# A change to a kernel

A Trainium2 kernel in raw Bass. Each change is traced through the code before it is run; then its result is given, and at the end why.

## The inputs

From the reference program:

~~~python
kernel_name = 'mk_gps_d1_gnn_r8_ab5e6f'
~~~

The reference program's inputs, by name, type and shape:

~~~text
x: float32 [1250, 512]
src: int32 [40000]
dst: int32 [40000]
L0_gnn_W1: float32 [512, 256]
L0_gnn_b1: float32 [256]
L0_gnn_W2: float32 [256, 128]
L0_gnn_b2: float32 [128]
L0_gnn_W3: float32 [128, 128]
L0_gnn_b3: float32 [128]
L0_gnn_W4: float32 [512, 512]
L0_gnn_b4: float32 [512]
L0_mix_base_centers: float32 [8, 16, 64]
L0_mix_center_deltas: float32 [8, 16, 64]
L0_mix_log_scales: float32 [8, 16]
L0_mix_log_amps: float32 [8, 16]
L0_mix_movement_scale_param: float32 [1]
L0_mix_temperature: float32 [1]
L0_mix_qkv_w: float32 [1536, 512]
L0_mix_out_w: float32 [512, 512]
L0_ffn_Wg: float32 [512, 8]
L0_ffn_W1: float32 [8, 512, 256]
L0_ffn_b1: float32 [8, 256]
L0_ffn_W2: float32 [8, 256, 512]
L0_ffn_b2: float32 [8, 512]
L0_ffn_ln_g: float32 [512]
L0_ffn_ln_b: float32 [512]
L0_ffn_out_g: float32 [512]
L0_ffn_out_b: float32 [512]
~~~

## The kernel

This version passes the check below. Parts that the changes do not touch are left out, as marked.

~~~python
from contextlib import ExitStack
import concourse.bass as bass
from concourse import mybir
ALU = mybir.AluOpType
ACT = mybir.ActivationFunctionType
AX = mybir.AxisListType
F32 = mybir.dt.float32
F32R = mybir.dt.float32r
F16 = mybir.dt.float16
I32 = mybir.dt.int32
R = 125
DUO = 2
ROUND = 12582912.0
def tools(nc, ctx, phase):
    def sb(name, shape, dtype=F32):
        return ctx.enter_context(nc.sbuf_tensor(f"{phase}_{name}", shape, dtype))
    def banks(name, count):
        return ctx.enter_context(nc.psum_tensor(f"{phase}_{name}", [128, count, 512], F32))
    def sem(name):
        return ctx.enter_context(nc.semaphore(f"{phase}_{name}"))
    return sb, banks, sem
# ... lines 22 to 31 left out
def adjacency(nc, src, dst, ident, zero_hot, adj, dinv):
    n_nodes = adj.shape[2]
    tiles = n_nodes // R
    groups = src.shape[0] // (DUO * R)
# ... lines 36 to 38 left out
    with ExitStack() as ctx:
        sb, banks, sem = tools(nc, ctx, "adjacency")
# ... lines 41 to 64 left out
        rows = sb("rows", [R, 3, n_nodes])
        degree = sb("degree", [R, tiles])
        root = sb("root", [R, tiles])
        ps = banks("ps", 8)
# ... lines 69 to 99 left out
        def _(pool):
# ... lines 101 to 108 left out
            for b in range(tiles):
                own = rows[:, b % 3, b * R:(b + 1) * R]
                pool.wait_ge(counts_out, b + 1)
                nc.gpsimd.tensor_tensor(own, own, ident[0:R, 0:R], ALU.add).then_inc(loops_in, 1)
        @block.vector
        def _(dve):
# ... lines 115 to 127 left out
            link(nc.vector.tensor_scalar(first_less[:, :, :], group_col[:, :, :], -float(groups), None, ALU.add))
            link(nc.vector.tensor_scalar(last_less[:, :, :], group_col[:, :, :], -1.0, -1.0, ALU.mult, ALU.add))
            link(nc.vector.tensor_scalar(low_end[:, :], low[:, :], -float(R - 1), None, ALU.add))
# ... lines 131 to 136 left out
            for n, col in enumerate((src_col, dst_col)):
# ... lines 138 to 146 left out
            link(nc.vector.tensor_scalar(bounds_f[:, 0:tiles], ps[0:1, 1, 0:tiles], float(groups), float(groups - 1), ALU.add, ALU.min))
            link(nc.vector.tensor_scalar(span_f[:, 0, :], ps[0:1, 1, tiles:2 * tiles], -1.0, None, ALU.mult))
            link(nc.vector.tensor_tensor(span_f[:, 1, :], span_f[:, 0, :], bounds_f[:, 0:tiles], ALU.subtract))
            link(nc.vector.tensor_scalar(span_f[:, 2, :], span_f[:, 1, :], 1.0 / visits, 0.5 - 0.5 / visits, ALU.mult, ALU.add))
            link(nc.vector.tensor_scalar(span_f[:, 3, :], span_f[:, 2, :], ROUND, None, ALU.add))
            link(nc.vector.tensor_scalar(bounds_f[:, tiles:2 * tiles], span_f[:, 3, :], -ROUND, 1.0, ALU.add, ALU.max))
# ... lines 153 to 156 left out
            for b in range(tiles):
# ... lines 158 to 171 left out
                if b >= 1:
                    dve.wait_ge(root_ready, b)
                    nc.vector.reciprocal(dinv[:, b - 1:b], root[:, b - 1:b]).then_inc(dinv_ready, 1)
            dve.wait_ge(root_ready, tiles)
            nc.vector.reciprocal(dinv[:, tiles - 1:tiles], root[:, tiles - 1:tiles]).then_inc(dinv_ready, 1)
        @block.scalar
        def _(act):
            def scale_rows(b):
                act.wait_ge(loops_in, b + 1)
                act.wait_ge(dinv_ready, b + 1)
                nc.scalar.mul(rows[:, b % 3, :], rows[:, b % 3, :], dinv[:, b:b + 1]).then_inc(rows_scaled, 1)
            def blocks_out(b):
                for n, (t0, t1) in enumerate(turn_groups):
# ... lines 185 to 187 left out
            for b in range(tiles):
# ... lines 189 to 193 left out
                nc.scalar.activation(rows[:, b % 3, :].rearrange("p (c n) -> p c n", n=part), count_rows(b),
# ... lines 195 to 203 left out
        def _(pe):
            pe.wait_ge(edge_f, 2)
            for n, edges in enumerate((src_f, dst_f)):
                for q in range(2 * DUO):
                    last = nc.tensor.transpose(ps[0:R, 2 + n, q * rows_in:(q + 1) * rows_in], edges[:, q * R:(q + 1) * R],
                                               ident[0:rows_in, 0:rows_in])
                last.then_inc(edge_turned, 1)
            pe.wait_ge(cand_ready, 2)
            for g in range(2):
                last = nc.tensor.transpose(ps[0:2 * tiles, 0, g * rows_in:(g + 1) * rows_in], candidates[:, g, :],
                                           ident[0:rows_in, 0:rows_in])
            last.then_inc(cand_turned, 1)
            pe.wait_ge(extreme_ready, 1)
            nc.tensor.transpose(ps[0:1, 1, 0:2 * tiles], extreme[:, :], ident[0:2 * tiles, 0:2 * tiles]).then_inc(extreme_turned, 1)
# ... lines 218 to 220 left out
            def turn(b):
                pe.wait_ge(rows_scaled, b + 1)
                for n, (t0, t1) in enumerate(turn_groups):
                    g = 3 * b + n
                    if g >= 2:
                        pe.wait_ge(block_out, g - 1)
                    for t in range(t0, t1):
                        last = nc.tensor.transpose(ps[0:R, 6 + (b + n) % 2, (t - t0) * R:(t - t0 + 1) * R],
                                                   rows[:, b % 3, t * R:(t + 1) * R], ident[0:R, 0:R])
                    last.then_inc(block_turned, 1)
            before = 0
            for b in range(tiles):
                if b >= 2:
                    pe.wait_ge(counts_out, b - 1)
                    turn(b - 2)
                rounds = pe.value_load(bounds[0:1, tiles + b:tiles + b + 1], min_val=1, max_val=groups // visits + 1)
                first = 3 * (b % 2)
                for c, width in enumerate((512, 512, 256)):
# ... lines 239 to 253 left out
            turn(tiles - 2)
            turn(tiles - 1)
def turn_normalised(nc, name, x_tiles, ident, turned_hi, turned_lo, eps, gain=None, offset=None):
    tiles = x_tiles.shape[1]
    width = x_tiles.shape[2]
    blocks = width // 128
    with ExitStack() as ctx:
        sb, banks, sem = tools(nc, ctx, name)
# ... lines 262 to 269 left out
        ps = banks("ps", 2)
# ... lines 271 to 277 left out
        hi_ready = sem("hi_ready")
        lo_ready = sem("lo_ready")
# ... lines 280 to 285 left out
        def _(sp):
            for n, row in enumerate((gain, offset)):
# ... lines 288 to 294 left out
        def _(dve):
            for t in range(tiles):
                if t >= 2:
                    dve.wait_ge(moments_ready, t - 1)
                nc.vector.bn_stats(stats[:, t % 2, :], x_tiles[:, t, :]).then_inc(stats_ready, 1)
# ... lines 300 to 302 left out
            nc.vector.reciprocal(scale[:, :], root[:, :]).then_inc(scale_ready, 1)
            dve.wait_ge(scale_ready, 1)
            for t in range(tiles + 1):
                if t < tiles:
                    if t >= 2:
                        dve.wait_ge(turned, t - 1)
                    nc.vector.tensor_scalar(unit[:, t % 2, :], x_tiles[:, t, :], moments[:, t, 0:1], scale[:, t:t + 1],
                                            ALU.subtract, ALU.mult).then_inc(unit_ready, 1)
                if t >= 1:
                    n = t - 1
                    at = slice(n * R, (n + 1) * R)
                    dve.wait_ge(hi_ready, n + 1)
                    whole = turned_view(n) if gain is None else affine[:, n % 2, :].rearrange("p (k n) -> p k n", n=R)
                    nc.vector.tensor_tensor(turned_lo[:, :, at], whole, turned_hi[:, :, at].bitcast(F32),
                                            ALU.subtract).then_inc(lo_ready, 1)
        @block.scalar
        def _(act):
# ... lines 320 to 322 left out
            for t in range(tiles):
                act.wait_ge(turned, t + 1)
                whole = turned_view(t)
                if gain is not None:
                    act.wait_ge(gains_in, 32)
                    if t >= 2:
                        act.wait_ge(lo_ready, t - 1)
# ... lines 330 to 335 left out
                nc.scalar.copy(turned_hi[:, :, t * R:(t + 1) * R], whole).then_inc(hi_ready, 1)
        @block.tensor
        def _(pe):
            for t in range(tiles):
                pe.wait_ge(unit_ready, t + 1)
                if t >= 2:
                    pe.wait_ge(lo_ready, t - 1)
                for k in range(blocks):
                    last = nc.tensor.transpose(turned_view(t)[:, k, :], unit[:, t % 2, k * 128:(k + 1) * 128],
                                               ident[0:R, 0:R])
# ... lines 346 to 348 left out
def graph_layers(nc, turned_hi, turned_lo, adj, dinv, weights, biases, kept):
    n_nodes = adj.shape[2]
    tiles = n_nodes // R
    chunks = spans(n_nodes, 500)
    sizes = [tuple(w.shape) for w in weights]
    with ExitStack() as ctx:
        sb, banks, sem = tools(nc, ctx, "graph")
# ... lines 356 to 362 left out
        ps = banks("ps", 8)
# ... lines 364 to 373 left out
        def _(sp):
# ... lines 375 to 378 left out
            for b in biases:
                m = b.shape[0] // 128
# ... lines 381 to 384 left out
        def _(dve):
# ... lines 386 to 388 left out
            nc.vector.tensor_tensor(w1_lo[:, :, :], w1[:, :, :], w1_hi[:, :, :].bitcast(F32), ALU.subtract).then_inc(w1_part, 1)
# ... lines 390 to 400 left out
        def _(act):
            act.wait_ge(w_in, 16 * 5)
            done = 0
            for n in range(3):
                _, _, _, out_blocks, first = layers[n]
                for m in range(out_blocks):
                    act.wait_ge(gathered, done + 1)
                    for c, (a, b) in enumerate(chunks):
                        nc.scalar.activation(kept[:, first + m, a:b], ps[:, 3 * (done % 2) + c, 0:b - a], ACT.Relu,
# ... lines 410 to 412 left out
        def _(pe):
            pe.wait_ge(w1_part, 2)
            pe.wait_ge(w_in, 16 * 5)
            rows = 0
            done = 0
            for n in range(3):
                w, depth, source, out_blocks, first = layers[n]
# ... lines 420 to 422 left out
                for t in range(tiles):
                    if rows >= 2:
                        pe.wait_ge(rows_out, rows - 1)
                    to = ps[0:R, 6 + t % 2, 0:wide]
                    at = slice(t * R, (t + 1) * R)
                    for k in range(depth):
                        if n:
                            last = nc.tensor.matmul(to, kept[:, source + k, at], w[:, k, :],
                                                    start=(k == 0), stop=(k == depth - 1))
                        else:
                            nc.tensor.matmul(to, turned_hi[:, k, at], w1_hi[:, k, :], start=(k == 0), stop=False)
                            nc.tensor.matmul(to, turned_hi[:, k, at], w1_lo[:, k, :], start=False, stop=False)
                            last = nc.tensor.matmul(to, turned_lo[:, k, at], w1_hi[:, k, :],
                                                    start=False, stop=(k == depth - 1))
                    last.then_inc(rows_done, 1)
                    rows += 1
                for m in range(out_blocks):
                    if done >= 2:
                        pe.wait_ge(kept_ready, len(chunks) * (done - 1))
                    for t in range(tiles):
                        if m == 0:
                            pe.wait_ge(rows_out, rows - tiles + t + 1)
                        for c, (a, b) in enumerate(chunks):
# ... lines 446 to 450 left out
CODES = 64
def splat_constants(nc, a, ident, center_hi, center_lo, columns, part_mask, head_sum, inv_temp):
    heads, splats, depth = a["base_centers"].shape
    pairs = heads // 2
    with ExitStack() as ctx:
        sb, banks, sem = tools(nc, ctx, "splats")
# ... lines 457 to 480 left out
        ps = banks("ps", 2)
# ... lines 482 to 491 left out
        def _(pool):
# ... lines 493 to 499 left out
            for h in range(2):
# ... lines 501 to 504 left out
                last = nc.gpsimd.memset(head_sum[depth * h:depth * (h + 1), at:at + 3 * splats].bitcast(F32), 1.0)
            last.then_inc(cleared, 1)
        @block.sync
        def _(sp):
            sp.wait_ge(cleared, 1)
            for h in range(2):
                for r in range(3):
                    rows = slice(CODES * h + splats * r, CODES * h + splats * (r + 1))
                    own = slice(depth * h, depth * (h + 1))
                    for to, name in ((base, "base_centers"), (delta, "center_deltas")):
                        sp.dma_start(to[rows, :, own], a[name].rearrange("(p h) s d -> h s p d", h=2)[h]).then_inc(loaded, 16)
                    for to, name in ((log_scale, "log_scales"), (log_amp, "log_amps")):
                        sp.dma_start(to[rows, :], a[name].rearrange("(p h) s -> h s p", h=2)[h],
                                     allow_slow_non_contiguous=True).then_inc(loaded, 16)
            sp.dma_start(move[:, :], a["movement_scale_param"].partition_broadcast(128)).then_inc(loaded, 16)
            sp.dma_start(temp[:, :], a["temperature"].partition_broadcast(R)).then_inc(loaded, 16)
# ... lines 521 to 530 left out
        def _(dve):
# ... lines 532 to 538 left out
            link(nc.vector.tensor_scalar(move_one[:, :], move_exp[:, :], 1.0, None, ALU.add))
            link(nc.vector.reciprocal(move_rec[:, :], move_one[:, :]))
            link(nc.vector.tensor_scalar(move_by[:, :], move_rec[:, :], 0.1, None, ALU.mult))
            link(nc.vector.scalar_tensor_tensor(out=centers[:, :, :], in0=delta[:, :, :], scalar=move_by[:, 0:1],
                                                in1=base[:, :, :], op0=ALU.mult, op1=ALU.add))
            nc.vector.tensor_copy(center_f[:, :, :], centers[:, :, :]).then_inc(centers_ready, 1)
            link(nc.vector.tensor_tensor(squares[:, :, :], centers[:, :, :], centers[:, :, :], ALU.mult))
            link(nc.vector.tensor_reduce(center_sq[:, :], squares[:, :, :], AX.X, ALU.add))
            link(nc.vector.tensor_scalar(clipped[:, :], scales[:, :], 0.0001, 2.0, ALU.max, ALU.min))
            link(nc.vector.tensor_tensor(scale_sq[:, :], clipped[:, :], clipped[:, :], ALU.mult))
            link(nc.vector.tensor_scalar(var_eps[:, :], scale_sq[:, :], 1e-8, None, ALU.add))
            link(nc.vector.reciprocal(inv_var[:, :], var_eps[:, :]))
# ... lines 551 to 559 left out
            link(nc.vector.reciprocal(inv_temp[:, :], temp_max[:, :]))
            dve.wait_ge(halved, 1)
            nc.vector.tensor_tensor(center_lo[:, :, :], center_f[:, :, :], center_hi[:, :, :].bitcast(F32), ALU.subtract)
        @block.tensor
        def _(pe):
            pe.wait_ge(cleared, 2)
            for n in range(3):
                last = nc.tensor.matmul(ps[:, 1, n:n + 1], mask_rows[:, n, :], ident[0:1, 0:1], start=True, stop=True)
            last.then_inc(masks_turned, 1)
            pe.wait_ge(centers_ready, 1)
            for p in range(pairs):
                last = nc.tensor.transpose(ps[:, 0, p * 128:(p + 1) * 128], center_f[:, p, :], ident[:, :])
            last.then_inc(centers_turned, 1)
def attention(nc, a, ident, x_hi, x_lo, attended):
    n_nodes = x_hi.shape[2]
    tiles = n_nodes // R
    pairs = a["base_centers"].shape[0] // 2
    splats = a["base_centers"].shape[1]
    depth = a["base_centers"].shape[2]
    features = x_hi.shape[1] * 128
    blocks = x_hi.shape[1]
    wide = attended.shape[2]
# ... lines 582 to 589 left out
    maxima = [("max", m) for m in range(3 * tiles)] + [("turn", 0)]
# ... lines 591 to 594 left out
    def side_steps(more):
        number = 0
        plan = []
        for h in range(2):
            left = list(prepare) if h == 0 and more else []
            for n in range(slots):
# ... lines 601 to 606 left out
                for _ in range(0 if n < 3 else 2 if n in doubled else 1):
                    if left:
                        steps.append(left.pop(0))
                plan.append([(number + i, kind, index) for i, (kind, index) in enumerate(steps)])
# ... lines 611 to 614 left out
    with ExitStack() as ctx:
        sb, banks, sem = tools(nc, ctx, "attention")
# ... lines 617 to 622 left out
        splat_constants(nc, a, ident, center_hi, center_lo, columns, part_mask, head_sum, inv_temp)
# ... lines 624 to 627 left out
        w_hi = sb("w_hi", [128, 3, blocks, 128], F32R)
        w_lo = sb("w_lo", [128, 3, blocks, 128], F32R)
# ... lines 630 to 641 left out
        v_hi = sb("v_hi", [R, tiles, 2, depth + 1], F32R)
        v_lo = sb("v_lo", [R, tiles, 2, depth + 1], F32R)
        v_next_hi = sb("v_next_hi", [R, tiles, 2, depth], F32R)
        v_next_lo = sb("v_next_lo", [R, tiles, 2, depth], F32R)
# ... lines 646 to 653 left out
        mixed = sb("mixed", [depth + 1, 2, 2 * quarter])
        ps = banks("ps", 8)
# ... lines 656 to 668 left out
        def pair_of_banks(first, rows):
            return ps[0:rows, first:first + 2, 0:quarter]
        def turned_v(at_bank, g):
            t0, t1 = v_groups[g]
            return ps[0:R, at_bank, 0:(t1 - t0) * 128].rearrange("p (t h d) -> p t h d", h=2, d=depth)
# ... lines 674 to 676 left out
        def _(sp):
# ... lines 678 to 685 left out
            def store(p, h, half):
                sp.wait_ge(s["mixed_out"], p * 4 + 2 * h + half + 2)
                sp.dma_start(attended[bass.ds(p * 2 + h, 1), :, 2 * quarter * half:2 * quarter * (half + 1)].rearrange("a d n -> (a d) n"),
# ... lines 689 to 706 left out
        def _(pool):
# ... lines 708 to 717 left out
            def head_v(h):
                nc.gpsimd.tensor_copy(v_hi[:, :, h, 0:depth], v_next_hi[:, :, h, :].bitcast(F32))
                nc.gpsimd.tensor_copy(v_lo[:, :, h, 0:depth], v_next_lo[:, :, h, :].bitcast(F32)).then_inc(s["v_in"], 1)
# ... lines 721 to 735 left out
        def _(dve):
            def write_q(n, h):
                rows = slice(CODES * h, CODES * (h + 1))
                dve.wait_ge(s["weights_parted"], n * 6 + 3)
                nc.vector.scalar_tensor_tensor(out=q_stack[rows, h, 0:n_nodes], in0=weight_hi[rows, 0, :].bitcast(F32),
                                               scalar=part_mask[rows, 0:1], in1=weight_amp[rows, 0, :],
                                               op0=ALU.mult, op1=ALU.add).then_inc(s["q_in"], 1)
# ... lines 743 to 745 left out
            def side(step, first, n, head, in_loop, started):
# ... lines 747 to 753 left out
                if kind == "w":
                    nc.vector.tensor_tensor(w_lo[:, i, :, :], turned_w(held), w_hi[:, i, :, :].bitcast(F32), ALU.subtract).then_inc(s["side_free"], 1)
                elif kind in ("q", "k"):
                    at = n * 6 + (0 if kind == "q" else 3) + i
                    nc.vector.tensor_tensor(side_lo[:, a0:a1], ps[:, held, 0:a1 - a0], side_hi[:, a0:a1].bitcast(F32), ALU.subtract).then_inc(s["side_free"], 1)
                    nc.vector.tensor_copy(square_hi[:, a0:a1], square[:, i % 2, 0:a1 - a0]).then_inc(s["squares_parted"], 1)
                    dve.wait_ge(s["squares_parted"], at + 1)
                    nc.vector.tensor_tensor(square_lo[:, a0:a1], square[:, i % 2, 0:a1 - a0], square_hi[:, a0:a1].bitcast(F32),
                                            ALU.subtract).then_inc(s["squares_ready"], 1)
                elif kind in ("q_dist", "k_dist"):
# ... lines 764 to 770 left out
                    if m == 1:
# ... lines 772 to 774 left out
                        nc.vector.scalar_tensor_tensor(out=k_next[:, a0:a1], in0=weight_hi[:, 1, a0:a1].bitcast(F32),
                                                       scalar=part_mask[:, 1:2], in1=weight_amp[:, 1, a0:a1],
                                                       op0=ALU.mult, op1=ALU.add).then_inc(s["k_next_in"], 1)
                elif kind == "v":
                    nc.vector.tensor_copy(v_rows[:, a0:a1], ps[:, held, 0:a1 - a0]).then_inc(s["side_free"], 1)
                elif kind == "v_turn":
                    t0, t1 = v_groups[i]
                    nc.vector.tensor_tensor(v_next_lo[:, t0:t1, :, :], turned_v(held, i), v_next_hi[:, t0:t1, :, :].bitcast(F32),
                                            ALU.subtract).then_inc(s["side_free"], 1)
                elif kind == "max":
                    t, c = divmod(i, 3)
# ... lines 786 to 791 left out
                elif kind == "turn":
# ... lines 793 to 799 left out
                    nc.vector.tensor_tensor(shift_lo[:, :], shift[:, :], shift_hi[:, :].bitcast(F32), ALU.subtract).then_inc(s["shift_parted"], 1)
            def one_pair(p, more):
                for h in range(2):
                    for n in range(slots):
# ... lines 804 to 810 left out
                        nc.vector.tensor_tensor(prob_lo[:, n % 3, :], prob[:, n % 2, :], prob_hi[:, n % 3, :].bitcast(F32),
                                                ALU.subtract).then_inc(s["prob_lo_ready"], 1)
# ... lines 813 to 819 left out
            for number, (kind, i) in enumerate(opening):
# ... lines 821 to 828 left out
        def _(act):
            def side(step, first, n, in_loop, started):
# ... lines 831 to 836 left out
                if kind == "w":
                    nc.scalar.copy(w_hi[:, i, :, :], turned_w(held)).then_inc(s["side_scaled"], 1)
# ... lines 839 to 853 left out
            def mix_out(p, h, half):
                act.wait_ge(s["mix_step"], (p * 2 + h) * slots + (half + 1) * tiles)
                act.wait_ge(stored[half], (p * 2 + h + 1) * 16)
                nc.scalar.copy(mixed[:, half, :].rearrange("p (a n) -> p a n", a=2), pair_of_banks(6, depth + 1)).then_inc(s["mixed_out"], 1)
# ... lines 858 to 879 left out
            for number, (kind, i) in enumerate(opening):
# ... lines 881 to 885 left out
        def _(pe):
            def side(step, first, n, head, h, in_loop):
# ... lines 888 to 893 left out
                if kind == "w":
                    pe.wait_ge(s["raw_in"], n * 48 + 48)
                    for k in range(blocks):
                        last = nc.tensor.transpose(turned_w(held)[:, k, :], raw[:, i, k * 128:(k + 1) * 128], ident[:, :])
                elif kind in ("q", "k", "v"):
                    m = "qkv".index(kind)
                    for k in range(blocks):
                        for x in (x_hi, x_lo):
                            nc.tensor.matmul(to, w_hi[:, m, k, :], x[:, k, a0:a1], start=(k == 0 and x is x_hi), stop=False)
                        last = nc.tensor.matmul(to, w_lo[:, m, k, :], x_hi[:, k, a0:a1], start=False, stop=(k == blocks - 1))
                elif kind in ("q_dist", "k_dist"):
                    pe.wait_ge(s["own_in"], n + 1)
                    pe.wait_ge(s["squares_ready"], n * 6 + (1 if kind == "q_dist" else 4) + i)
                    products = ((own_hi, side_hi), (own_lo, side_hi), (own_hi, side_lo), (head_sum, square_hi), (head_sum, square_lo))
                    for m, (w, x) in enumerate(products):
                        last = nc.tensor.matmul(to, w[:, :], x[:, a0:a1], start=(m == 0), stop=(m == 4))
                elif kind == "v_turn":
                    t0, t1 = v_groups[i]
                    for t in range(t0, t1):
                        last = nc.tensor.transpose(ps[0:R, held, (t - t0) * 128:(t - t0 + 1) * 128], v_rows[:, t * R:(t + 1) * R], ident[:, :])
                elif kind == "max":
                    t, c = divmod(i, 3)
# ... lines 916 to 922 left out
                elif kind == "turn":
                    pe.wait_ge(s["max_ready"], head + 1)
                    last = nc.tensor.transpose(ps[0:tiles, held, 0:R], row_max[:, :], ident[0:R, 0:R])
# ... lines 926 to 928 left out
            def one_pair(p, more):
                def mix(h, n):
                    half, t = divmod(n, tiles)
# ... lines 932 to 937 left out
                    for m, (v, prb) in enumerate(((v_hi, prob_hi), (v_lo, prob_hi), (v_hi, prob_lo))):
                        if m == 2:
                            pe.wait_ge(s["prob_lo_ready"], at + 1)
                        for c in range(2):
                            last = nc.tensor.matmul(ps[0:depth + 1, 6 + c, 0:quarter], v[:, t, h, :],
                                                    prb[:, n % 3, c * quarter:(c + 1) * quarter],
                                                    start=(t == 0 and m == 0), stop=(t == tiles - 1 and m == 2),
                                                    skip_group_check=True)
                    last.then_inc(s["mix_step"], 1)
                for h in range(2):
                    head = p * 2 + h
                    pe.wait_ge(s["k_in"], p + 1)
                    pe.wait_ge(s["shift_in"], head * 32 + 32)
                    def logits(n):
                        half, t = divmod(n, tiles)
                        if n >= 2 or h == 1:
                            pe.wait_ge(s["prob_ready"], head * slots + n - 1)
                        for c in range(2):
                            at = (2 * half + c) * quarter
                            last = nc.tensor.matmul(ps[0:R, 2 + 2 * (n % 2) + c, 0:quarter], k_stack[:, t * R:(t + 1) * R],
                                                    q_stack[:, h, at:at + quarter], start=True, stop=True)
                        last.then_inc(s["logits_ready"], 1)
                    logits(0)
                    if h == 1:
                        mix(0, slots - 1)
                    for n in range(slots):
                        if n + 1 < slots:
                            logits(n + 1)
                        if n >= 1:
                            mix(h, n - 1)
                        for step in head_steps(h, more)[n]:
                            side(step, first_number(p), p + 1, head + 1, 1 - h, True)
                mix(1, slots - 1)
            pe.wait_ge(s["ready"], 4)
            for number, (kind, i) in enumerate(opening):
                side((number, kind, i), 0, 0, 0, 0, False)
# ... lines 974 to 984 stand in the diff
        w_hi = sb("w_hi", [128, 2, blocks, width], F32R)
        w_lo = sb("w_lo", [128, 2, blocks, width], F32R)
        offset = sb("offset", [R, width])
        heads = sb("heads", [128, 2, n_nodes])
# ... lines 989 to 1002 stand in the diff
                    sp.wait_ge(s["raw_turned"], n - 1)
                sp.dma_start(raw[:, n % 2, :], w[n % blocks * 128:(n % blocks + 1) * 128, :]).then_inc(raw_in[n % 2], 16)
# ... lines 1005 to 1079 stand in the diff
        sb, banks, sem = tools(nc, ctx, name)
        stats = sb("stats", [R, 2, 6])
        moments = sb("moments", [R, tiles, 2])
        root = sb("root", [R, tiles])
        scale = sb("scale", [R, tiles])
        eps_col = sb("eps_col", [R, 1])
        rows = sb("rows", [R, 2, width])
        names = "eps_in rows_in stats_ready moments_ready root_ready scale_ready unit_ready gained shifted finished stored"
        s = {n: sem(n) for n in names.split()}
        block = ctx.enter_context(nc.Block())
        @block.sync
        def _(sp):
            if gain is not None:
                sp.dma_start(rows[:, 0, :], gain.partition_broadcast(R)).then_inc(s["rows_in"], 16)
                sp.dma_start(rows[:, 1, :], offset.partition_broadcast(R)).then_inc(s["rows_in"], 16)
                for t in range(tiles):
                    sp.wait_ge(s["finished"], t + 1)
                    sp.dma_start(out[t * R:(t + 1) * R, :], x_tiles[:, t, :]).then_inc(s["stored"], 16)
                sp.wait_ge(s["stored"], 16 * tiles)
        @block.gpsimd
        def _(pool):
            nc.gpsimd.memset(eps_col[:, :], eps).then_inc(s["eps_in"], 1)
            if gain is not None:
                pool.wait_ge(s["rows_in"], 32)
                for t in range(tiles):
                    pool.wait_ge(s["gained"], t + 1)
                    nc.gpsimd.tensor_tensor(x_tiles[:, t, :], out_tiles[:, t, :], rows[:, 1, :], ALU.add).then_inc(s["shifted"], 1)
        @block.vector
        def _(dve):
            for t in range(tiles):
                if t >= 2:
                    dve.wait_ge(s["moments_ready"], t - 1)
                nc.vector.bn_stats(stats[:, t % 2, :], x_tiles[:, t, :]).then_inc(s["stats_ready"], 1)
                dve.wait_ge(s["stats_ready"], t + 1)
                nc.vector.bn_aggr(moments[:, t, :], stats[:, t % 2, :]).then_inc(s["moments_ready"], 1)
            dve.wait_ge(s["root_ready"], 1)
            nc.vector.reciprocal(scale[:, :], root[:, :]).then_inc(s["scale_ready"], 1)
            dve.wait_ge(s["scale_ready"], 1)
            for t in range(tiles):
                nc.vector.tensor_scalar(out_tiles[:, t, :], x_tiles[:, t, :], moments[:, t, 0:1], scale[:, t:t + 1],
                                        ALU.subtract, ALU.mult).then_inc(s["unit_ready"], 1)
                if gain is not None:
                    dve.wait_ge(s["rows_in"], 32)
                    dve.wait_ge(s["unit_ready"], t + 1)
                    nc.vector.tensor_tensor(out_tiles[:, t, :], out_tiles[:, t, :], rows[:, 0, :], ALU.mult).then_inc(s["gained"], 1)
                    if t >= 1:
                        dve.wait_ge(s["shifted"], t)
                        nc.vector.tensor_tensor(x_tiles[:, t - 1, :], x_tiles[:, t - 1, :], residual[:, t - 1, :], ALU.add).then_inc(s["finished"], 1)
            if gain is not None:
                dve.wait_ge(s["shifted"], tiles)
                nc.vector.tensor_tensor(x_tiles[:, tiles - 1, :], x_tiles[:, tiles - 1, :], residual[:, tiles - 1, :], ALU.add).then_inc(s["finished"], 1)
# ... lines 1131 to 1135 left out
def gate(nc, x_hi, x_lo, w_gate, b2, ident, unit, share, mixed):
    tiles, experts = share.shape[1], share.shape[2]
    width = b2.shape[1]
    blocks = w_gate.shape[0] // 128
    with ExitStack() as ctx:
        sb, banks, sem = tools(nc, ctx, "gate")
        w = sb("w", [128, blocks, experts])
        w_hi = sb("w_hi", [128, blocks, experts], F32R)
        w_lo = sb("w_lo", [128, blocks, experts], F32R)
# ... lines 1145 to 1150 left out
        total = sb("total", [R, tiles])
# ... lines 1152 to 1162 left out
        ps = banks("ps", 5)
# ... lines 1164 to 1179 left out
        def _(dve):
# ... lines 1181 to 1188 left out
            link(nc.vector.tensor_copy(w_hi[:, :, :], w[:, :, :]))
            nc.vector.tensor_tensor(w_lo[:, :, :], w[:, :, :], w_hi[:, :, :].bitcast(F32), ALU.subtract).then_inc(s["parted"], 1)
# ... lines 1191 to 1193 left out
            nc.vector.tensor_tensor(less[:, :, :], logit[:, :, :], along(top_logit[:, :]), ALU.subtract).then_inc(s["less_ready"], 1)
            dve.wait_ge(s["exp_ready"], 1)
            link(nc.vector.tensor_reduce(total[:, :], exps[:, :, :], AX.X, ALU.add))
            link(nc.vector.reciprocal(total_rec[:, :], total[:, :]))
# ... lines 1198 to 1205 left out
            link(nc.vector.tensor_tensor(pair_sum[:, :], best[:, :, 0], best[:, :, 1], ALU.add))
            link(nc.vector.reciprocal(pair_rec[:, :], pair_sum[:, :]))
# ... lines 1208 to 1212 left out
            nc.vector.tensor_tensor(share[:, :, :], weighed[:, 0, :, :], weighed[:, 1, :, :], ALU.add).then_inc(s["shared"], 1)
# ... lines 1214 to 1217 left out
            for t in range(tiles):
                dve.wait_ge(s["biased"], t + 1)
                nc.vector.tensor_tensor(mixed[:, t, :], ps[0:R, 3 + t % 2, :], unit[:, t, :], ALU.add).then_inc(s["bias_out"], 1)
        @block.tensor
        def _(pe):
            pe.wait_ge(s["parted"], 1)
            for t in range(tiles):
                at = slice(t * R, (t + 1) * R)
                for k in range(blocks):
                    for m, (left, right) in enumerate(((x_hi, w_hi), (x_hi, w_lo), (x_lo, w_hi))):
                        last = nc.tensor.matmul(ps[0:R, 0, t * experts:(t + 1) * experts], left[:, k, at], right[:, k, :],
# ... lines 1229 to 1231 left out
            for t in range(tiles):
                if t == 8:
                    pe.wait_ge(s["turn_out"], 1)
                last = nc.tensor.transpose(ps[0:experts, 1 + t // 4 % 2, t % 4 * R:(t % 4 + 1) * R], share[:, t, :], ident[0:R, 0:R])
# ... lines 1236 to 1243 left out
def experts_mix(nc, x_hi, x_lo, w1, b1, w2, share, mixed):
    tiles = mixed.shape[1]
    n_nodes = x_hi.shape[2]
    experts, width, hidden = w1.shape
    k1, k2 = width // 128, hidden // 128
    chunks = spans(n_nodes, 500)
    with ExitStack() as ctx:
        sb, banks, sem = tools(nc, ctx, "experts")
# ... lines 1252 to 1261 left out
        ps = banks("ps", 8)
# ... lines 1263 to 1280 left out
        def _(dve):
            def split_w1(e):
# ... lines 1283 to 1285 left out
                nc.vector.tensor_tensor(w1_lo[:, :, :], raw1[:, :, :], w1_hi[:, :, :].bitcast(F32), ALU.subtract).then_inc(s["w1_lo_ready"], 1)
            def expert(e, last):
# ... lines 1288 to 1290 left out
                nc.vector.tensor_tensor(w2_lo[:, :, :], raw2[:, :, :], w2_hi[:, :, :].bitcast(F32), ALU.subtract).then_inc(s["w2_lo_ready"], 1)
                for m in range(k2):
                    for c, (a, b) in enumerate(chunks):
# ... lines 1294 to 1297 left out
                        nc.vector.tensor_tensor(act_lo[:, m, a:b], act_f[:, m, a:b], act_hi[:, m, a:b].bitcast(F32), ALU.subtract).then_inc(s["act_lo_ready"], 1)
                if not last:
                    split_w1(e + 1)
                for t in range(tiles):
                    dve.wait_ge(s["output"], e * tiles + (t + 1))
                    nc.vector.scalar_tensor_tensor(out=mixed[:, t, :], in0=ps[0:R, 6 + t % 2, :],
                                                   scalar=share[:, t, e:e + 1] if last else share[:, t, bass.ds(e, 1)],
                                                   in1=mixed[:, t, :], op0=ALU.mult, op1=ALU.add).then_inc(s["added"], 1)
# ... lines 1306 to 1312 left out
        def _(act):
            act.sem_inc(s["act_lo_ready"], parts)
            with act.Fori(0, experts) as e:
                act.wait_ge(s["bias_in"], e * 16 + 16)
                for m in range(k2):
                    for c, (a, b) in enumerate(chunks):
# ... lines 1319 to 1324 left out
        def _(pe):
            with pe.Fori(0, experts) as e:
                pe.wait_ge(s["w1_lo_ready"], e + 2)
                for m in range(k2):
                    for c, (a, b) in enumerate(chunks):
                        n = m * len(chunks) + c
                        pe.wait_ge(s["act_ready"], e * parts + (n + 1))
                        for k in range(k1):
                            for i, (w, x) in enumerate(((w1_hi, x_hi), (w1_hi, x_lo), (w1_lo, x_hi))):
                                last = nc.tensor.matmul(ps[:, n, 0:b - a], w[:, k, m * 128:(m + 1) * 128], x[:, k, a:b],
                                                        start=(k == 0 and i == 0), stop=(k == k1 - 1 and i == 2))
                        last.then_inc(s["projected"], 1)
                pe.wait_ge(s["w2_lo_ready"], e + 2)
                for t in range(tiles):
                    at = slice(t * R, (t + 1) * R)
                    chunk = [c for c, (a, b) in enumerate(chunks) if a <= t * R < b][0]
                    pe.wait_ge(s["act_lo_ready"], e * parts + (parts + (k2 - 1) * len(chunks) + chunk + 1))
                    pe.wait_ge(s["added"], e * tiles + (tiles + t - 1))
                    for k in range(k2):
                        for i, (h, w) in enumerate(((act_hi, w2_hi), (act_hi, w2_lo), (act_lo, w2_hi))):
                            last = nc.tensor.matmul(ps[0:R, 6 + t % 2, :], h[:, k, at], w[:, k, :],
                                                    start=(k == 0 and i == 0), stop=(k == k2 - 1 and i == 2))
                    last.then_inc(s["output"], 1)
def constants(nc, ident, zero_hot, x, x_tiles):
    with ExitStack() as ctx:
        sb, banks, sem = tools(nc, ctx, "constants")
        zeroed = sem("zeroed")
        x_in = sem("x_in")
        block = ctx.enter_context(nc.Block())
        @block.sync
        def _(sp):
            sp.dma_start(x_tiles[:, :, :], x.rearrange("(t p) n -> p t n", p=R)).then_inc(x_in, 16)
            sp.wait_ge(x_in, 16)
        @block.gpsimd
        def _(pool):
            nc.gpsimd.memset(ident[:, :], 0.0).then_inc(zeroed, 1)
            nc.gpsimd.memset(zero_hot[:, :], 0.0)
            pool.wait_ge(zeroed, 1)
            nc.gpsimd.affine_select(out=ident[:, :], in_=ident[:, :], compare_op=ALU.not_equal, fill=1.0,
                                    base=0, pattern=[[-1, 128]], channel_multiplier=1)
def graph_transformer(nc, a, out):
    n_nodes, width = a["x"].shape
    tiles = n_nodes // R
    blocks = width // 128
    heads, _, depth = a["L0_mix_base_centers"].shape
    experts = a["L0_ffn_W1"].shape[0]
# ... lines 1371 to 1376 stand in the diff
        with ExitStack() as first:
            sb, banks, sem = tools(nc, first, "mixers")
            kept = sb("kept", [128, blocks, n_nodes])
            with ExitStack() as own:
                sb, banks, sem = tools(nc, own, "inputs")
                x_hi = sb("x_hi", [128, blocks, n_nodes], F32R)
                x_lo = sb("x_lo", [128, blocks, n_nodes], F32R)
                with ExitStack() as graph:
                    sb, banks, sem = tools(nc, graph, "edges")
                    zero_hot = sb("zero_hot", [R, 512], F16)
                    x_tiles = sb("x_tiles", [R, tiles, width])
                    adj = sb("adj", [R, tiles, n_nodes])
                    dinv = sb("dinv", [R, tiles])
                    constants(nc, ident, zero_hot, a["x"], x_tiles)
                    turn_normalised(nc, "norm1", x_tiles, ident, x_hi, x_lo, eps)
                    adjacency(nc, a["src"], a["dst"], ident, zero_hot, adj, dinv)
                    graph_layers(nc, x_hi, x_lo, adj, dinv, [a[f"L0_gnn_W{n}"] for n in (1, 2, 3)],
                                 [a[f"L0_gnn_b{n}"] for n in (1, 2, 3)], kept)
                attention(nc, {k[len("L0_mix_"):]: v for k, v in a.items() if k.startswith("L0_mix_")}, ident, x_hi, x_lo, attended)
# ... lines 1396 to 1402 stand in the diff
            share = sb("share", [R, tiles, experts])
            f_hi = sb("f_hi", [128, blocks, n_nodes], F32R)
            f_lo = sb("f_lo", [128, blocks, n_nodes], F32R)
            normalise(nc, "norm2", x_new, unit, eps)
            turn_normalised(nc, "norm3", unit, ident, f_hi, f_lo, eps, a["L0_ffn_ln_g"], a["L0_ffn_ln_b"])
            gate(nc, f_hi, f_lo, a["L0_ffn_Wg"], a["L0_ffn_b2"], ident, unit, share, mixed)
            experts_mix(nc, f_hi, f_lo, a["L0_ffn_W1"], a["L0_ffn_b1"], a["L0_ffn_W2"], share, mixed)
            normalise(nc, "norm4", mixed, unit, eps, a["L0_ffn_out_g"], a["L0_ffn_out_b"], x_new, out)
INPUTS = (["x", "src", "dst"] + [f"L0_gnn_{w}{n}" for n in (1, 2, 3, 4) for w in "Wb"]
          + ["L0_mix_" + n for n in ("base_centers", "center_deltas", "log_scales", "log_amps", "movement_scale_param",
                                     "temperature", "qkv_w", "out_w")]
          + ["L0_ffn_" + n for n in ("Wg", "W1", "b1", "W2", "b2", "ln_g", "ln_b", "out_g", "out_b")])
def kernel(**inputs):
    import numpy as np
    import concourse.bacc as bacc
    from concourse.bass_utils import run_bass_kernel_spmd as run
    nc = bacc.Bacc("TRN2", target_bir_lowering=False, num_devices=1)
    arrays = {f"in_{name}": np.ascontiguousarray(inputs[name]) for name in INPUTS}
    args = {name[3:]: nc.dram_tensor(name, v.shape, mybir.dt.from_np(v.dtype), kind="ExternalInput").ap()
            for name, v in arrays.items()}
    out = nc.dram_tensor("out_0", inputs["x"].shape, F32, kind="ExternalOutput").ap()
    graph_transformer(nc, args, out)
    return run(nc, [arrays], core_ids=[0]).results[0]["out_0"]
~~~

## The check

Each version is built for the chip and then run in the instruction-level simulator with its race detector on. The run must end, and the outputs must be finite and agree with the reference within bounds. A version can fail by a data race, a semaphore race, a deadlock, NaN or inf, wrong values, a read of memory that it has not written, or a refusal by the build. The simulator fills memory that was never written with NaN and refuses most reads of bytes that still belong to an earlier tile. The race detector takes semaphore waits and drains, with what follows from them, as order. Queue order serves between TensorE's matmuls and transposes, except in the row-tile case below; on another engine it does not order a compute instruction's write after an earlier compute instruction's read, whatever the distance. It also counts as data races, when nothing orders them, two engines on one PSUM bank and 32-partition quadrant, reads included; two matmuls from different row tiles of one tiling mode into one bank and quadrant; and two Pool instructions in which different Q7 cores both read or both write the same 16 partitions, the cores being counted from each operand's start partition. A wait on an engine's compute instruction covers its earlier compute instructions. Most reads of SBUF or PSUM bytes last written under another tensor's name are refused, padding included.

## Change 1, to the kernel above

~~~diff
--- before.py
+++ after.py
@@ -974,11 +974,13 @@
             with pe.Fori(0, pairs - 1) as p:
                 one_pair(p, True)
             one_pair(pairs - 1, False)
-def combine(nc, x, attended, graph_w, graph_b, out_w, ident, kept, x_tiles):
+def combine(nc, x, attended, inverses, graph_w, graph_b, out_w, ident, kept, x_tiles):
     tiles, width = x_tiles.shape[1], x_tiles.shape[2]
     n_nodes = kept.shape[2]
     blocks = width // 128
     depth = attended.shape[1] - 1
+    heads_n, cuts = attended.shape[0], 8
+    early = 6
     with ExitStack() as ctx:
         sb, banks, sem = tools(nc, ctx, "combine")
         raw = sb("raw", [128, 2, width])
@@ -989,14 +991,18 @@
         total = sb("total", [128, 2, n_nodes])
         part_hi = sb("part_hi", [128, 2 * blocks, n_nodes], F32R)
         part_lo = sb("part_lo", [128, 2 * blocks, n_nodes], F32R)
-        ps = banks("ps", 4)
-        names = "x_in offset_in raw_turned w_hi_ready w_lo_ready offset_added reciprocal_ready divided hi_ready lo_ready summed tile_out"
+        sums = sb("sums", [heads_n * cuts, attended.shape[2] // cuts])
+        inverse = sb("inverse", [heads_n * cuts, attended.shape[2] // cuts])
+        ps = banks("ps", 8)
+        names = "x_in offset_in sums_in inverse_ready inverse_stored raw_turned w_hi_ready w_lo_ready offset_added divided hi_ready lo_ready summed tile_out"
         s = {name: sem(name) for name in names.split()}
         raw_in = [sem("raw_in_0"), sem("raw_in_1")]
         heads_in = [sem("heads_in_0"), sem("heads_in_1")]
         block = ctx.enter_context(nc.Block())
         @block.sync
         def _(sp):
+            for h in range(heads_n):
+                sp.dma_start(sums[cuts * h:cuts * (h + 1), :], attended[h, depth, :].rearrange("(c n) -> c n", c=cuts)).then_inc(s["sums_in"], 16)
             for n in range(2 * blocks):
                 w = (graph_w, out_w)[n // blocks]
                 if n >= 2:
@@ -1005,75 +1011,110 @@
                 if n == 0:
                     sp.dma_start(x_tiles[:, :, :], x.rearrange("(t p) n -> p t n", p=R)).then_inc(s["x_in"], 16)
                     sp.dma_start(offset[:, :], graph_b.partition_broadcast(R)).then_inc(s["offset_in"], 16)
+                if n == blocks - 1:
+                    sp.wait_ge(s["inverse_ready"], 1)
+                    sp.dma_start(inverses.rearrange("h (c n) -> (h c) n", c=cuts), inverse[:, :]).then_inc(s["inverse_stored"], 16)
         @block.gpsimd
         def _(pool):
-            for k in range(blocks):
-                if k >= 2:
-                    pool.wait_ge(s["lo_ready"], k - 1)
+            def load_heads(k):
                 for h in range(2):
                     rows = slice(depth * h, depth * (h + 1))
                     pool.dma_start(heads[rows, k % 2, :], attended[2 * k + h, 0:depth, 0:n_nodes]).then_inc(heads_in[k % 2], 16)
+                pool.wait_ge(s["inverse_stored"], 16)
+                for h in range(2):
+                    rows = slice(depth * h, depth * (h + 1))
                     pool.dma_start(total[rows, k % 2, :],
-                                   attended[2 * k + h, depth, 0:n_nodes].partition_broadcast(depth)).then_inc(heads_in[k % 2], 16)
+                                   inverses[2 * k + h, 0:n_nodes].partition_broadcast(depth)).then_inc(heads_in[k % 2], 16)
+            load_heads(0)
+            load_heads(1)
             pool.wait_ge(s["x_in"], 16)
             pool.wait_ge(s["offset_in"], 16)
             for t in range(tiles):
                 nc.gpsimd.tensor_tensor(x_tiles[:, t, :], x_tiles[:, t, :], offset[:, :], ALU.add).then_inc(s["offset_added"], 1)
+            for k in range(2, blocks):
+                pool.wait_ge(s["lo_ready"], blocks + k - 1)
+                load_heads(k)
         @block.vector
         def _(dve):
-            for n in range(2 * blocks):
+            def w_low(n):
                 dve.wait_ge(s["w_hi_ready"], n + 1)
                 w, o = divmod(n, blocks)
                 nc.vector.tensor_tensor(w_lo[:, w, :, o * 128:(o + 1) * 128], ps[:, n % 2, :].rearrange("p (k n) -> p k n", n=128),
                                         w_hi[:, w, :, o * 128:(o + 1) * 128].bitcast(F32), ALU.subtract).then_inc(s["w_lo_ready"], 1)
+            for n in range(blocks):
+                w_low(n)
+            dve.wait_ge(s["sums_in"], 16 * heads_n)
+            nc.vector.reciprocal(inverse[:, :], sums[:, :]).then_inc(s["inverse_ready"], 1)
+            for k in range(blocks):
+                dve.wait_ge(s["hi_ready"], k + 1)
+                nc.vector.tensor_tensor(part_lo[:, k, :], kept[:, k, :], part_hi[:, k, :].bitcast(F32),
+                                        ALU.subtract).then_inc(s["lo_ready"], 1)
+            for n in range(blocks, 2 * blocks):
+                w_low(n)
             for k in range(blocks):
                 dve.wait_ge(heads_in[k % 2], 64 * (k // 2 + 1))
-                nc.vector.reciprocal(total[:, k % 2, :], total[:, k % 2, :]).then_inc(s["reciprocal_ready"], 1)
-                dve.wait_ge(s["reciprocal_ready"], k + 1)
                 nc.vector.tensor_tensor(heads[:, k % 2, :], heads[:, k % 2, :], total[:, k % 2, :], ALU.mult).then_inc(s["divided"], 1)
                 dve.wait_ge(s["hi_ready"], blocks + k + 1)
                 nc.vector.tensor_tensor(part_lo[:, blocks + k, :], heads[:, k % 2, :], part_hi[:, blocks + k, :].bitcast(F32),
                                         ALU.subtract).then_inc(s["lo_ready"], 1)
-            for k in range(blocks):
-                dve.wait_ge(s["hi_ready"], k + 1)
-                nc.vector.tensor_tensor(part_lo[:, k, :], kept[:, k, :], part_hi[:, k, :].bitcast(F32),
-                                        ALU.subtract).then_inc(s["lo_ready"], 1)
             dve.wait_ge(s["offset_added"], tiles)
             for t in range(tiles):
                 dve.wait_ge(s["summed"], t + 1)
-                nc.vector.tensor_tensor(x_tiles[:, t, :], ps[0:R, 2 + t % 2, :], x_tiles[:, t, :], ALU.add).then_inc(s["tile_out"], 1)
+                nc.vector.tensor_tensor(x_tiles[:, t, :], ps[0:R, 2 + t % early, :], x_tiles[:, t, :], ALU.add).then_inc(s["tile_out"], 1)
         @block.scalar
         def _(act):
-            for n in range(2 * blocks):
+            def w_high(n):
                 act.wait_ge(s["raw_turned"], n + 1)
                 w, o = divmod(n, blocks)
                 nc.scalar.copy(w_hi[:, w, :, o * 128:(o + 1) * 128], ps[:, n % 2, :].rearrange("p (k n) -> p k n", n=128)).then_inc(s["w_hi_ready"], 1)
+            for n in range(blocks):
+                w_high(n)
             for k in range(blocks):
                 nc.scalar.copy(part_hi[:, k, :], kept[:, k, :]).then_inc(s["hi_ready"], 1)
+            for n in range(blocks, 2 * blocks):
+                w_high(n)
             for k in range(blocks):
                 act.wait_ge(s["divided"], k + 1)
                 nc.scalar.copy(part_hi[:, blocks + k, :], heads[:, k % 2, :]).then_inc(s["hi_ready"], 1)
         @block.tensor
         def _(pe):
-            for n in range(2 * blocks):
+            def turn(n):
                 pe.wait_ge(raw_in[n % 2], 16 * (n // 2 + 1))
                 if n >= 2:
                     pe.wait_ge(s["w_lo_ready"], n - 1)
                 for k in range(blocks):
                     last = nc.tensor.transpose(ps[:, n % 2, k * 128:(k + 1) * 128], raw[:, n % 2, k * 128:(k + 1) * 128], ident[:, :])
                 last.then_inc(s["raw_turned"], 1)
+            def products(t, k):
+                at = slice(t * R, (t + 1) * R)
+                w, kk = divmod(k, blocks)
+                for m, (left, right) in enumerate(((part_hi, w_hi), (part_hi, w_lo), (part_lo, w_hi))):
+                    last = nc.tensor.matmul(ps[0:R, 2 + t % early, :], left[:, k, at], right[:, w, kk, :],
+                                            start=(k == 0 and m == 0), stop=(k == 2 * blocks - 1 and m == 2))
+                if k == 2 * blocks - 1:
+                    last.then_inc(s["summed"], 1)
+            for n in range(blocks):
+                turn(n)
+            pe.wait_ge(s["w_lo_ready"], blocks)
+            for k in range(blocks):
+                pe.wait_ge(s["lo_ready"], k + 1)
+                for t in range(early):
+                    products(t, k)
+                if k == 1:
+                    turn(blocks)
+                    turn(blocks + 1)
+                if k == blocks - 1:
+                    for n in range(blocks + 2, 2 * blocks):
+                        turn(n)
             pe.wait_ge(s["w_lo_ready"], 2 * blocks)
-            pe.wait_ge(s["lo_ready"], 2 * blocks)
-            for t in range(tiles):
-                if t >= 2:
-                    pe.wait_ge(s["tile_out"], t - 1)
-                at = slice(t * R, (t + 1) * R)
+            for k in range(blocks, 2 * blocks):
+                pe.wait_ge(s["lo_ready"], k + 1)
+                for t in range(early):
+                    products(t, k)
+            for t in range(early, tiles):
+                pe.wait_ge(s["tile_out"], t - early + 1)
                 for k in range(2 * blocks):
-                    w, kk = divmod(k, blocks)
-                    for m, (left, right) in enumerate(((part_hi, w_hi), (part_hi, w_lo), (part_lo, w_hi))):
-                        last = nc.tensor.matmul(ps[0:R, 2 + t % 2, :], left[:, k, at], right[:, w, kk, :],
-                                                start=(k == 0 and m == 0), stop=(k == 2 * blocks - 1 and m == 2))
-                last.then_inc(s["summed"], 1)
+                    products(t, k)
 def normalise(nc, name, x_tiles, out_tiles, eps, gain=None, offset=None, residual=None, out=None):
     tiles, width = x_tiles.shape[1], x_tiles.shape[2]
     with ExitStack() as ctx:
@@ -1371,6 +1412,7 @@
     padded = (n_nodes + 7) // 8 * 8
     eps = 1e-5
     attended = nc.dram_tensor("attended", (heads, depth + 1, padded), F32, kind="Internal").ap()
+    inverses = nc.dram_tensor("inverses", (heads, padded), F32, kind="Internal").ap()
     with ExitStack() as ctx:
         sb, banks, sem = tools(nc, ctx, "layer")
         ident = sb("ident", [128, 128])
@@ -1396,7 +1438,7 @@
             second = ctx.enter_context(ExitStack())
             sb, banks, sem = tools(nc, first, "residual")
             x_new = sb("x_new", [R, tiles, width])
-            combine(nc, a["x"], attended, a["L0_gnn_W4"], a["L0_gnn_b4"], a["L0_mix_out_w"], ident, kept, x_new)
+            combine(nc, a["x"], attended, inverses, a["L0_gnn_W4"], a["L0_gnn_b4"], a["L0_mix_out_w"], ident, kept, x_new)
             sb, banks, sem = tools(nc, first, "mixture")
             unit = sb("unit", [R, tiles, width])
             mixed = sb("mixed", [R, tiles, width])
~~~

### Trace

1. Hunks, in order.
 - Signature and locals: `inverses`, `heads_n`, `cuts = 8`, `early = 6`.
 - Allocations: `sums` and `inverse`, `ps` from 4 to 8 banks. Semaphores `sums_in`, `inverse_ready`, `inverse_stored` come in and `reciprocal_ready` goes.
 - SP: eight loads of sum rows, and one store of `inverse` to DRAM after n = blocks-1.
 - Pool: `load_heads(k)`. 0 and 1 go first, then the offset adds, then 2 and 3. `total` now loads from `inverses`.
 - DVE: the low halves split into two runs of `w_low`, one small reciprocal, kept parts before head parts, final bank `2 + t % early`.
 - Act: `w_high` split around the kept copies.
 - PE: `turn` and `products`, with six accumulators open in banks 2..7.
 - Caller: DRAM tensor `inverses` and the new argument.

2. Sizes. The widths (512, 512, 256) and R = 125 fit n_nodes = 1250, tiles = 10. The transpose view of a 512-column bank by 128 gives blocks = 4 and width 512. With depth 64 there are heads = 8, and padded = 1256. So `sums` and `inverse` are [64, 157], since 1256 / 8 = 157 exactly. They add 1256 bytes per partition. The printed tensors live in combine come to about 181 kB against roughly 208 KiB, so space is not close. PSUM: 8 banks of 2 KiB fill the 16 KiB. Every earlier phase takes its banks inside its own `ExitStack`, and attention also asked for 8, so nothing printed still holds one.

3. Shapes of the new DMAs. `attended[h, depth, :]` has 1256 elements viewed as [8, 157], going to `sums[8h:8h+8, :]`. The store views `inverses` as "(h c) n". The h stride 1256 equals 8 × 157, so the merge is regular, and partition 8h+c maps back to head h, column 157c. For h = 7, c = 7 the last element is 1255, in bounds. Values therefore return to the right head. Dim 0 alone carries SBUF partitions, as needed.

4. Is the padding 1250..1255 of row `depth` written? The old code read only 0:n_nodes and the new one reads all 1256. The `store` writes `attended[..., :, 2*quarter*half : 2*quarter*(half+1)]`, both halves, all depth+1 rows. The definition of `quarter` is left out. For banks of at most 512 and `wide = attended.shape[2]`, wide/4 = 314 is the natural value, and two halves of 628 cover 1256. The contents come from `q_stack[:, h, at:at+quarter]`, whose filling beyond n_nodes is left out too. The logits matmul already read it in the passing version, where unwritten bytes would be NaN or refused. With zero padding, each exp is 1 and the sum is 1250, so the reciprocal is finite. Only a zero sum would give inf, and nothing printed suggests one. `total` takes only 0:n_nodes in any case. This closes on printed store bounds, with a small residue about unseen filling.

5. Could the new SP wait deadlock? SP order: eight sum loads, raw 0, x, offset, raw 1, wait raw_turned ≥ 1, raw 2, wait ≥ 2, raw 3, then `sp.wait_ge(s["inverse_ready"], 1)`. DVE reaches the reciprocal after w_low(0..3). Those need w_hi_ready 4, so raw_turned 4, so raw_in[1] = 32, which raw 3 supplies before the wait. turn(2) waits for w_lo_ready 1 and turn(3) for 2, both from earlier trips. `sums_in` reaches 16·8 = 128, the exact total, so partial completions of several DMAs cannot satisfy it early. SP gets through, stores, then n = 4 waits raw_turned ≥ 3, already met.

6. Pool. load_heads(0) issues two head loads, then waits inverse_stored ≥ 16. One DMA alone increments it, so 16 means the DRAM bytes have landed. The `total` loads follow on that wait, which orders the DRAM write before the read. Each k makes 4 × 16 = 64 on heads_in[k % 2], and DVE waits for 64, 64, 128, 128. For k = 2 Pool waits lo_ready ≥ 4+2-1 = 5. The first four increments are kept parts, and the fifth is the read of `heads[:, 0, :]` for k = 0, issued after the multiply that read `total[:, 0, :]`. Act's read of that slot is also behind it through hi_ready 5. k = 3 waits 6, slot 1 likewise. The reuse is ordered, and heads_in gets no new increment before its previous wait has passed.

7. DVE and Act counts. hi_ready: kept 1..4, heads 5..8; DVE waits k+1 and then blocks+k+1. The multiply needs no reciprocal wait now, since `total` arrives already inverted by DMA. The subtraction that reads `heads` comes after hi_ready, which Act raises after `divided`, so the same-engine read-after-write is covered. `inverse` is read only by the store after inverse_ready. Act runs w_high 0..3, four kept copies without waits, w_high 4..7, then heads; DVE follows the same sequence, so neither waits on the other's later work.

8. PE, first phase. It waits w_lo_ready ≥ 4: all four column pieces of w = 0 are in w_hi and w_lo, Act's being implied by DVE's w_hi_ready wait. k = 0: lo_ready 1, tiles 0..5 into banks 2..7, start on k = 0, m = 0. After k = 1, turn(4) wants raw_in[0] = 48 and w_lo_ready 3. turn(5) wants raw_in[1] = 48 and w_lo_ready 4. SP's raw 5 needs raw_turned ≥ 4, already there. After k = 3, turn(6) wants w_lo_ready 5. DVE reaches w_low(4) after its four kept parts, with w_hi_ready 5 from Act after raw_turned 5. turn(7) wants 6. None waits on something PE has yet to issue.

9. Does interleaving break accumulation? By the Trainium skill's PSUM page, `first_mm` clears written-bits of its own 2 KiB bank and quadrants only. Banks 2..7 each hold one group, and transposes touch banks 0 and 1, so partial sums survive. Are banks 0 and 1 free of collisions? turn(n) waits for w_low(n-2), which followed w_high(n-2), and w_high(n) then waits raw_turned n+1. PE, Act and DVE alternate strictly in each bank.

10. PE, second phase and tail. k = 4..7 wait w_lo_ready 8 and lo_ready 5..8. At k = 7 tiles 0..5 raise summed 1..6 in order. DVE reads bank 2 for t = 0 while PE may write banks 3..7, which are distinct. t = 6 waits tile_out ≥ 1 before restarting bank 2; t = 9 waits 4 before bank 5. DVE's reads for t = 6..9 wait summed 7..10 at 2 + t % 6 = 2..5. The counts agree, and `offset_added` 10 orders Pool's `x_tiles` writes ahead.

11. Operands. The reciprocal is SBUF fp32 to SBUF fp32 at partition 0; the final add takes one PSUM and one SBUF tensor. Whether the group check objects to six open groups is not stated in the Trainium skill. They sit in separate banks with one start and one stop each, the regular form.

12. Weighing. No ordering or count fault was found. The riskiest new access is the read of the padded sum columns; the two-half `store` slice closes it as to coverage. Next is the DRAM round trip, closed by `pool.wait_ge(s["inverse_stored"], 16)`. The expectation is a pass, with small doubt over unseen padding values.

Verdict before the run: it passes the check (chance of passing: 90 in 100).

### Result

The version passed the check.

## Why change 1 passed

A near version deadlocked:

~~~text
DeadlockException: Deadlock detected!
simulate(): machine quiescent with 37 timeline(s) still parked — deadlock:
  core 0 I-8049: parked on SemWait { wait: SyncWait { sync_type: semaphore, id: 152, ant_name: Some("combine_inverse_ready"), wait_mode: sem_ge_imm, wait_value: Some(1), wait_reg: None }, receive_overhead_ns: 0 }
  core 0 I-8068: parked on SemWait { wait: SyncWait { sync_type: semaphore, id: 153, ant_name: Some("combine_inverse_stored"), wait_mode: sem_ge_imm, wait_value: Some(16), wait_reg: None }, receive_overhead_ns: 8 }
[cut]
~~~

From that version to this one:

~~~diff
--- before.py
+++ after.py
@@ -1012,4 +1012,5 @@
                     sp.dma_start(x_tiles[:, :, :], x.rearrange("(t p) n -> p t n", p=R)).then_inc(s["x_in"], 16)
                     sp.dma_start(offset[:, :], graph_b.partition_broadcast(R)).then_inc(s["offset_in"], 16)
+                if n == blocks - 1:
                     sp.wait_ge(s["inverse_ready"], 1)
                     sp.dma_start(inverses.rearrange("h (c n) -> (h c) n", c=cuts), inverse[:, :]).then_inc(s["inverse_stored"], 16)
~~~

The most fragile place is the new SP wait. DVE issues the reciprocal that raises `inverse_ready` only after `w_low(0)` to `w_low(3)`. Those need four raw turns, and so raw loads 0 to 3, which SP itself issues. The guard `if n == blocks - 1:` places `sp.wait_ge(s["inverse_ready"], 1)` after raw load 3, so everything DVE needs is already queued or reachable.

Without that line the wait falls under `if n == 0:`. SP then stops before raw load 1, and PE cannot turn piece 1. DVE stays at the hi/lo work for n = 1, and `inverse_ready` stays 0. The near run shows I-8049 parked on `combine_inverse_ready` ≥ 1, likely this SP wait. I-8068 is parked on `combine_inverse_stored` ≥ 16, likely Pool's wait in `load_heads(0)`, because the store stands behind SP's wait.

The deciding rule comes from the code: a queue must not wait for an event that needs its own later instructions. The DRAM round trip is ordered by Pool's wait for 16 on a semaphore that one DMA raises; the Trainium skill's DMA page takes the full increment as landed data. Six open accumulators keep to banks 2 to 7, one group each, and a reused bank waits on `tile_out`. Behaviour on a chip was not run.

The trace in hindsight. The forecast was right. Step 5 decided it: it walked SP to raw load 3 before the wait and showed that DVE needs exactly raw loads 0 to 3. The recount agrees: 1256 / 8 = 157, sums at 128, head slots at 64 and 128, `lo_ready` 5 and 6 for the reloads, `tile_out` 1 to 4 for tiles 6 to 9.

Step 4 rested partly on left-out lines: the value of `quarter` and "each exp is 1 and the sum is 1250" were guesses. The pass settles that the padded sums are readable and give nothing the check rejects, though not their value. It also settles step 11's doubt about six open groups.

To carry over. When a wait and a store are inserted into a queue that also feeds loads, list every load the awaited instruction depends on and check that the queue issues all of them before the wait.
